# A change to a kernel

A Trainium2 kernel in raw Bass. Each change is traced through the code before it is run; then its result is given, and at the end why.

## The inputs

From the reference program:

~~~python
kernel_name = 'mk_gnn_resnorm_d1_gnn_r16_9d0d69'
_drawn_inputs = setup_inputs
def setup_inputs(seed: int=0):
    np.random.seed(seed)
    _w = jnp.asarray
    def _rec_inputs():
        import jax
        import jax.numpy as jnp
        _gk = jax.random.key(seed)
        x = -0.0003713 + 1 * jax.random.normal(jax.random.fold_in(_gk, 1), (6250, 256), jnp.float32)
        src = jax.random.randint(jax.random.fold_in(_gk, 2), (100000,), 0, 6250, jnp.int32)
        dst = jax.random.randint(jax.random.fold_in(_gk, 3), (100000,), 0, 6250, jnp.int32)
        _o = jnp.argsort(dst, stable=True)
        src = src[_o]
        dst = dst[_o]
        return (x, src, dst)
    x, src, dst = _rec_inputs()
    def _L0_gnn_setup():
        import jax, jax.numpy as jnp
        import numpy as np
        N_NODES = 3125
        def _gcn_layer(h_in, W, b, src, dst, norm_edge, n_nodes):
            h = h_in @ W
            msg = h[src] * norm_edge[:, None]
            agg = jax.ops.segment_sum(msg, dst, num_segments=n_nodes)
            return agg + b
        key = jax.random.key(seed)
        ks = jax.random.split(key, 8)
        n, c_in, c_out = (N_NODES, 256, 256)
        hid = 2 * c_out
        E = 50000
        x = jax.random.normal(ks[0], (n, c_in), dtype=jnp.float32)
        edge_index = jax.random.randint(ks[1], (2, E), 0, n, dtype=jnp.int64)
        def glorot(k, fan_in, fan_out):
            s = jnp.sqrt(6.0 / (fan_in + fan_out)).astype(jnp.float32)
            return jax.random.uniform(k, (fan_in, fan_out), jnp.float32, -s, s)
        return {'x': x, 'edge_index': edge_index, 'W1': glorot(ks[2], c_in, hid), 'b1': jnp.zeros((hid,), jnp.float32), 'W2': glorot(ks[3], hid, hid), 'b2': jnp.zeros((hid,), jnp.float32), 'W3': glorot(ks[4], hid, c_out), 'b3': jnp.zeros((c_out,), jnp.float32)}
    _L0_gnn_all = _L0_gnn_setup()
    _L0_gnn_in = {k: v for k, v in _L0_gnn_all.items() if k in ('W1', 'b1', 'W2', 'b2', 'W3', 'b3')}
    del _L0_gnn_all
    return {'x': x, 'src': src, 'dst': dst, 'L0_gnn_W1': _L0_gnn_in['W1'], 'L0_gnn_b1': _L0_gnn_in['b1'], 'L0_gnn_W2': _L0_gnn_in['W2'], 'L0_gnn_b2': _L0_gnn_in['b2'], 'L0_gnn_W3': _L0_gnn_in['W3'], 'L0_gnn_b3': _L0_gnn_in['b3']}
def setup_inputs(seed=0):
    import zlib
    import numpy as np
    out = dict(_drawn_inputs(seed))
    spreads = {'L0_gnn_b1': (0.0, 0.267), 'L0_gnn_b2': (0.0, 0.1), 'L0_gnn_b3': (0.0, 0.1)}
    factors = {'L0_gnn_W1': 8.0}
    for name, (base, spread) in spreads.items():
        noise = np.random.default_rng([zlib.crc32(name.encode()), seed]).standard_normal(out[name].shape)
        drawn = base * np.exp(spread * noise) if base else spread * noise
        out[name] = jnp.asarray(drawn.astype(out[name].dtype))
    for name, factor in factors.items():
        out[name] = (out[name] * factor).astype(out[name].dtype)
    return out
~~~

## The kernel

This version passes the check below. Parts that the changes do not touch are left out, as marked.

~~~python
from contextlib import ExitStack
import concourse.bass as bass
from concourse import mybir
from concourse.alu_op_type import AluOpType as ALU
F32 = mybir.dt.float32
BF16 = mybir.dt.bfloat16
I32 = mybir.dt.int32
ACT = mybir.ActivationFunctionType
AX = mybir.AxisListType
P = 128
SLOTS = 18
FRONT = 9
GROUPS = [range(0, 1), range(1, 3), range(3, 6), range(6, 9), range(9, 12), range(12, 15), range(15, 18)]
SURE = 16
STAY = 12
USED = 4
ORDER = [*range(0, SURE - 1), *range(SURE, SLOTS), SURE - 1]
HOT_DVE = 32
HOT_ACT = 4
HALF = 64
SIDE = 4
HOT = HOT_DVE + HOT_ACT
LAST_PLACES = [(1, 2, 4), (3, 5, 5), (5, 9, 12)]
BIG = 1 << 20
DENSE_1 = 10
DENSE = 24
QUAD = 4
PARTS = 3
NONE = 255
PAIRS = 8
PIECES = [(0, 13), (13, 25), (25, 37), (37, 49)]
LN_EPS = 1e-5
def gnn_program(nc, x, src, dst, W1, b1, W2, b2, W3, b3, out):
    N, C = x.shape
    E = src.shape[0]
    HID = W1.shape[1]
    T = -(-N // P)
    LAST = N - (T - 1) * P
    CH = -(-E // P)
    RA = -(-CH // P)
    COLS = RA * P
    WHOLE = E // P
    REST = E - WHOLE * P
    SWEEP = -(-CH // SLOTS)
    HALVES = 2 * T
    LATE = (T - 1) * P
    KC, KH = C // P, HID // P
    WIDTH = [C, HID, C]
    HSTEPS = -(-CH // (2 * HOT))
    XG = 7
    XSTEPS = T // XG
    GATHER = T - DENSE
    CHUNKS = DENSE * P // (P * QUAD)
    SPAN = P * QUAD // HALF
    PER_HALF = HALF // QUAD
    QUADS = T * QUAD
    GATHER_1 = T - DENSE_1
    PER = 3
    MACRO = GATHER_1 - PER * DENSE_1
    WINDOWS = [0, GATHER_1, GATHER_1 + T]
    SHIFTS = [64, 32, 16, 8, 4, 2, 1]
    X_BY = [(0, 1), (0, 2), (1, 1), (0, 3), (1, 2), (0, 4), (1, 3)]
# ... lines 63 to 72 left out
    with ctx:
        def sb(name, shape, dt=F32):
            return ctx.enter_context(nc.sbuf_tensor(name, shape, dt))
        def sem(name):
            return ctx.enter_context(nc.semaphore(name))
        table = [nc.dram_tensor(f"table{i}", (T * P, w), F32).ap() for i, w in enumerate(WIDTH)]
        table_parts = [nc.dram_tensor("table0_parts", (T * P, PARTS * C), BF16).ap(), None,
                       nc.dram_tensor("table2_parts", (T * P, PARTS * C), BF16).ap()]
        places = nc.dram_tensor("places", (SLOTS, P), I32).ap()
        keys = nc.dram_tensor("keys", (COLS, P), I32).ap()
        built = nc.dram_tensor("built", (DENSE * P, T * P), BF16).ap()
# ... lines 84 to 109 left out
        HOT_WORDS = (HALF + HALVES) * HOT_DVE // 2
        works = made_tiles[:, :].bitcast(F32)
        work = [works[:, i * HOT_WORDS:(i + 1) * HOT_WORDS] for i in range(2)]
        ASIDE = 5
# ... lines 114 to 128 left out
        before = work[0][:, COLS:COLS + (T + 1) * RA].rearrange("p (t a) -> p t a", a=RA)
# ... lines 130 to 192 left out
        hT = sb("hT", [P, HID])
        made = sb("made", [P, HID])
        res = sb("res", [P, C])
        res_d, y3_d = agg[:, C:2 * C], aggT[:, 0:C]
# ... lines 197 to 201 left out
        ps_acc = ctx.enter_context(nc.psum_tensor("ps_acc", [P, HID], F32))
        ps_T = ctx.enter_context(nc.psum_tensor("ps_T", [P, HID], F32))
        ps_h = ctx.enter_context(nc.psum_tensor("ps_h", [P, 512], F32))
        ps_o = ctx.enter_context(nc.psum_tensor("ps_o", [P, HID], F32))
        ps_e = [ctx.enter_context(nc.psum_tensor(f"ps_e{i}", [P, 512], F32)) for i in range(2)]
        ps_d = ctx.enter_context(nc.psum_tensor("ps_d", [P, 512], F32))
        ps_l = ctx.enter_context(nc.psum_tensor("ps_l", [P, 512], F32))
# ... lines 209 to 278 left out
        o_done = sem("o_done")
        made_ready = sem("made_ready")
        made_free = sem("made_free")
        stored = sem("stored")
        y_step = sem("y_step")
        var_ready = sem("var_ready")
# ... lines 285 to 308 left out
        part_ready = sem("part_ready")
        parts_stored = sem("parts_stored")
        x_split = sem("x_split")
        x_parts_stored = sem("x_parts_stored")
# ... lines 313 to 319 left out
        X_UNITS = [(47 - 2 * i, 2, False) for i in range(22)] + [(3, 2, True), (1, 2, True), (0, 1, True)]
        X_DONE = [0, 0, 2, 5, 9, 15, 21, len(X_UNITS)]
        assert T == 49 and ASIDE == 5 and len(X_DONE) <= MACRO
        block = ctx.enter_context(nc.Block())
        def nth(phase, t):
            return phase * T + t
        def nth_of_windows(phase, t):
            return WINDOWS[phase] + t
        def flow_of_dense(k):
            return MACRO + PER + (PER + 1) * k
        def flow_in(m, b):
            return flow_of_dense(m - 1) + (b if b > 0 else -1)
        def tile_of_dense(k):
            return GATHER_1 - 1 + k
        def flow_of_last():
            return T - 2
        SIXES = (DENSE - DENSE_1) // 2
        def place_of(q, layer_1):
            if layer_1:
                return q + DENSE - DENSE_1 - 1
            return DENSE - 1 if isinstance(q, int) and q == DENSE_1 else q - DENSE_1 - 1
        def nth_window(phase, t, per, w):
            return (phase * T + t) * per + w
        def of_gather(t):
            return 2 * t - 1
        def of_dense(j):
            return 2 * j + 2
        @block.sync
        def _(sp):
            def edge_loads(to, of, shift, edges_in):
                cut = [(RA - 1) * P * P + shift, WHOLE * P + shift]
                q = WHOLE - (RA - 1) * P
                sp.dma_start(to[:, 0:RA - 1, :],
                             of[shift:cut[0]].rearrange("(a q p) -> q a p", q=P, p=P)).then_inc(edges_in, 16)
                sp.dma_start(to[0:q, RA - 1, :],
                             of[cut[0]:cut[1]].rearrange("(q p) -> q p", p=P)).then_inc(edges_in, 16)
                sp.dma_start(to[q:q + 1, RA - 1, 0:REST - shift],
                             of[cut[1]:E].rearrange("(q p) -> q p", q=1)).then_inc(edges_in, 16)
            sp.sem_inc(made_free, 1)
            sp.sem_inc(y3_free, 1)
            sp.sem_inc(y3_d_free, 1)
            for of in range(2):
                sp.sem_inc(tile_stored[of], 16 * len(PIECES))
            sp.wait_ge(cleared, 1)
            edge_loads(raw_dst, dst, 0, dst_in)
            sp.wait_ge(cleared, 2)
            edge_loads(raw_src, src, 0, src_in)
            sp.wait_ge(cleared, 3)
            edge_loads(raw_next, dst, 1, next_in)
            sp.wait_ge(cleared, 4)
            for g in range(XSTEPS):
                lo_t, hi_t = g * XG, (g + 1) * XG
                n = hi_t - lo_t - (g == XSTEPS - 1)
                sp.dma_start(xs[:, lo_t:lo_t + n, :],
                             x[lo_t * P:(lo_t + n) * P, :].rearrange("(t p) c -> p t c", p=P)).then_inc(x_in, 16)
            sp.dma_start(xs[0:LAST, T - 1, :], x[(T - 1) * P:N, :]).then_inc(x_in, 16)
            sp.wait_ge(place_done, 1)
            sp.dma_start(places[:, :], place[:, :]).then_inc(place_out, 16)
            sp.wait_ge(place_out, 16)
            sp.dma_start(src_wide, places.rearrange("(a k) p -> a k p", a=1).broadcast_to([P, SLOTS, P])).then_inc(wide_in, 16)
            sp.wait_ge(keys_made, 1)
            sp.dma_start(keys.rearrange("(a q) p -> q a p", q=P), raw_src).then_inc(keys_out, 16)
            for g in range(XSTEPS):
                by, nth_of = X_BY[g]
                sp.wait_ge(x_scaled[by], nth_of)
                sp.dma_start(table[0][g * XG * P:(g + 1) * XG * P, :].rearrange("(t p) c -> p t c", p=P),
                             xs[:, g * XG:(g + 1) * XG, :]).then_inc(table0_out, 16)
            def phases(per):
                for phase in range(3):
                    width = WIDTH[phase]
                    if phase == 0:
                        sp.wait_ge(table0_out, 16 * XSTEPS)
                    else:
                        sp.wait_ge(stored, 16 * T * phase)
                    def own_rows(t, n=None):
                        if n is None:
                            n = nth(phase, t) if per > 1 else nth_of_windows(phase, t)
                        sp.wait_ge(acc_used, n + 1)
                        if per == 1:
                            sp.wait_ge(slots_used, USED * n + 3)
                        sp.dma_start(acc[:, 0:width], table[phase][bass.ds(t * P, P), :]).then_inc(own_in, 16)
                    def store(t, s):
                        sp.wait_ge(made_ready, s + 1)
                        w = WIDTH[phase + 1]
                        sp.dma_start(table[phase + 1][bass.ds(t * P, P), :], made[:, 0:w]).then_inc(stored, 16)
                        sp.wait_ge(stored, 16 * s + 16)
                        sp.sem_inc(made_free, 1)
                    def store_built(q, j, of, piece):
                        sp.wait_ge(self_added, q + 1)
                        lo_h, hi_h = PIECES[piece]
                        sp.dma_start(built[bass.ds(j * P, P), lo_h * P:hi_h * P],
                                     making[of][:, lo_h:hi_h, :].rearrange("p h d -> p (h d)")).then_inc(tile_stored[of], 16)
                    def store_parts(t):
                        sp.wait_ge(part_ready, t + 1)
                        sp.dma_start(table_parts[2][bass.ds(t * P, P), :],
                                     parts[:, bass.ds(t, 1), :, :].rearrange("p a i c -> p (a i c)")).then_inc(parts_stored, 16)
                    def store_x_parts(u):
                        t, n, _ = X_UNITS[u]
                        sp.wait_ge(x_split, u + 1)
                        sp.dma_start(table_parts[0][t * P:(t + n) * P, :].rearrange("(t p) c -> p t c", p=P),
                                     parts[:, t:t + n, :, :].rearrange("p t i c -> p t (i c)")).then_inc(x_parts_stored, 16)
                    def residual(t, n, before):
                        if before is not None:
                            sp.wait_ge(y_step, 2 * before + 1)
                        sp.dma_start(res[0:n, :], x[bass.ds(t * P, n), :]).then_inc(res_in, 16)
                    def result(t, n):
                        sp.wait_ge(y_ready, t + 1)
                        sp.dma_start(out[bass.ds(t * P, n), :], y3[0:n, :]).then_inc(y_stored, 16)
                        sp.wait_ge(y_stored, 16 * t + 16)
                        sp.sem_inc(y3_free, 1)
                    def dense_residual(j, n, first=False):
                        if not first:
                            sp.wait_ge(y_step, 2 * of_dense(j - 1) + 1)
                        sp.dma_start(res_d[0:n, :], x[bass.ds((GATHER + j) * P, n), :]).then_inc(res_d_in, 16)
                    def dense_result(j, n):
                        sp.wait_ge(y_d_ready, j + 1)
                        sp.dma_start(out[bass.ds((GATHER + j) * P, n), :], y3_d[0:n, :]).then_inc(y_d_stored, 16)
                        sp.wait_ge(y_d_stored, 16 * j + 16)
                        sp.sem_inc(y3_d_free, 1)
                    def rows_and_store(t, s, *pieces, n=None):
                        before = t - 1 if n is None else n - 1
                        own_rows(t, n)
                        if pieces:
                            store_built(*pieces)
                        store(before, s)
                        if pieces:
                            store_built(*pieces[0:3], pieces[3] + 1)
                    def macro(m, of):
# ... lines 448 to 460 left out
                    own_rows(0)
                    if phase < 2 and per > 1:
                        with sp.Fori(1, T) as t:
                            rows_and_store(t, nth(phase, t - 1))
                        store(T - 1, nth(phase, T - 1))
                    elif phase == 0:
                        rows_and_store(1, 0)
                        for t in range(2, len(X_DONE)):
                            rows_and_store(t, t - 1)
                            for u in range(X_DONE[t - 1], X_DONE[t]):
                                store_x_parts(u)
                        with sp.Fori(len(X_DONE), MACRO) as t:
                            rows_and_store(t, t - 1)
                        macro(0, 0)
                        with sp.Fori(0, DENSE_1 // 2 - 1) as i:
                            for u in range(2):
                                macro(2 * i + u + 1, 1 - u)
                        macro(DENSE_1 - 1, 1)
                        store(tile_of_dense(DENSE_1 - 1), flow_of_last())
                        store(T - 1, T - 1)
                    elif phase == 1:
                        rows_and_store(1, nth(1, 0))
                        rows_and_store(2, nth(1, 1))
                        store_parts(0)
                        def three(i, u):
                            q = DENSE_1 + 2 * i + u
                            for b in range(3):
                                t = 6 * i + 3 * u + b + 3
                                own_rows(t)
                                for piece in ((0, 1), (2,), (3,))[b]:
                                    store_built(q, place_of(q, False), u, piece)
                                store(t - 1, nth(1, t - 1))
                                store_parts(t - 2)
                        for u in range(2):
                            three(0, u)
                        with sp.Fori(1, SIXES) as i:
                            for u in range(2):
                                three(i, u)
                        with sp.Fori(6 * SIXES + 3, T) as t:
                            rows_and_store(t, nth(1, t - 1))
                            store_parts(t - 2)
                        store_parts(T - 2)
                        store(T - 1, nth(1, T - 1))
                        store_parts(T - 1)
                    elif per > 1:
                        residual(0, P, None)
                        with sp.Fori(1, T - 1) as t:
                            own_rows(t)
                            residual(t, P, t - 1)
                            result(t - 1, P)
                        own_rows(T - 1)
                        residual(T - 1, LAST, T - 2)
                        result(T - 2, P)
                        result(T - 1, LAST)
                    else:
                        residual(0, P, None)
                        own_rows(1)
                        residual(1, P, 0)
                        dense_residual(0, P, True)
                        result(0, P)
                        with sp.Fori(2, GATHER - 1) as t:
                            result(t - 1, P)
                            dense_result(t - 2, P)
                            own_rows(t)
                            residual(t, P, of_gather(t - 1))
                            dense_residual(t - 1, P)
                        own_rows(GATHER - 1)
                        residual(GATHER - 1, P, of_gather(GATHER - 2))
                        dense_residual(DENSE - 1, LAST)
                        result(GATHER - 2, P)
                        dense_result(DENSE - 2, P)
                        result(GATHER - 1, P)
                        dense_result(DENSE - 1, LAST)
                sp.wait_ge(stored, 16 * 2 * T)
                if per > 1:
                    sp.wait_ge(y_stored, 16 * T)
                else:
                    sp.wait_ge(y_stored, 16 * GATHER)
                    sp.wait_ge(y_d_stored, 16 * DENSE)
                    sp.wait_ge(parts_stored, 16 * T)
                    sp.wait_ge(x_parts_stored, 16 * len(X_UNITS))
            sp.wait_ge(control_done, 1)
            general = sp.value_load(general_i[0:1, 0:1], min_val=0, max_val=1)
            with sp.If(general == 0):
                phases(1)
            with sp.Else():
                phases(SWEEP)
        @block.gpsimd
        def _(pool):
# ... lines 550 to 563 left out
            def gather(phase, k, of, nodes=T * P, in_parts=False):
                to, its = rows_of[phase][:, k, 0:WIDTH[phase]], table[phase]
                if in_parts:
                    to, its = rows_parts[:, k, :], table_parts[phase]
                g = next(i for i, s in enumerate(GROUPS) if k in s)
                pool.indirect_dma_start(
                    out=to, out_offset=None, in_=its[0:nodes, :],
                    in_offset=bass.IndirectOffsetOnAxis(ap=idx[:, of, k:k + 1], axis=0)).then_inc(landed[g], 16)
            def gather_if(need, phase, k, of, at_least, in_parts):
                g = next(i for i, s in enumerate(GROUPS) if k in s)
                with pool.If(need >= at_least):
                    gather(phase, k, of, in_parts=in_parts)
                with pool.Else():
                    pool.inc_swdge_sem([landed[g]], [16])
# ... lines 578 to 605 left out
            def one_window():
                for phase in range(3):
# ... lines 608 to 610 left out
                    else:
                        pool.wait_ge(stored, 16 * (T * phase - 1))
                        if phase == 2:
                            pool.wait_ge(parts_stored, 16 * (T - 1))
                        pool.sem_inc(pool_step, 1)
                        window(phase, nth_of_windows(phase, 0), WINDOWS[phase] % 2, None, LATE, phase == 2)
                        pool.wait_ge(stored, 16 * T * phase)
                        if phase == 2:
                            pool.wait_ge(parts_stored, 16 * T)
                        pool.sem_inc(pool_step, 1)
                    def two(i):
                        for u in range(2):
                            t = 2 * i + u + 1
                            need = pool.value_load(need_i[0:1, bass.ds(t, 1)], min_val=0, max_val=99)
                            window(phase, nth_of_windows(phase, t), (WINDOWS[phase] + u + 1) % 2, need,
                                   in_parts=phase == 2 or phase == 0 and first_parts)
# ... lines 627 to 647 left out
            def sweeps():
                for phase in range(3):
                    if phase == 0:
                        pool.wait_ge(table0_out, 16 * XSTEPS)
                    else:
                        pool.wait_ge(stored, 16 * T * phase)
                    pool.sem_inc(pool_step, 1)
                    if phase == 0:
# ... lines 656 to 667 left out
        def _(v_):
            v = nc.vector
            done = [0]
            def step(ins):
                done[0] += 1
                ins.then_inc(dve, 1)
                v_.wait_ge(dve, done[0])
# ... lines 675 to 703 left out
            with v_.Fori(0, HSTEPS) as i:
                for b in range(2):
                    v_.wait_ge(hot_used, 2 * i + b + 1)
                    c0 = (2 * i + b) * HOT
                    def aside(of, wide):
                        return of[:, bass.ds(c0, HOT_DVE)].rearrange("p (k c) -> p k c", c=SIDE).unsqueeze(2).broadcast_to(
                            [P, HOT_DVE // SIDE, wide, SIDE])
                    v.tensor_tensor(hot_v[b][:, :, 0:HALF, :],
# ... lines 712 to 757 left out
            def indices(base, of):
                v.tensor_copy(idx[:, of, :], srcT[:, bass.ds(base, SLOTS)]).then_inc(idx_ready, 1)
            def prepare(n, t, base, part, to=sel):
                if not isinstance(n, int) or n > 0:
                    if part == 0:
                        v_.wait_ge(slots_used, n * USED - 1)
                    else:
                        v_.wait_ge(opened, n + 1)
                k = part * FRONT
                v.scalar_tensor_tensor(to[:, k:k + FRONT, :],
                                       numbers.unsqueeze(1).broadcast_to([P, FRONT, P]),
                                       firsts[:, bass.ds(t, 1)],
                                       dstT[:, bass.ds(base + k, FRONT)].unsqueeze(2).broadcast_to([P, FRONT, P]),
                                       ALU.add, ALU.is_equal).then_inc((front_ready, back_ready)[part], 1)
            v.tensor_scalar(tile_i[:, :], srcT[:, 0:SLOTS], P.bit_length() - 1, None, ALU.arith_shift_right)
# ... lines 773 to 811 left out
            def early_and_late():
                v.tensor_tensor(late_hot, late_ids[:, :].unsqueeze(1).broadcast_to([P, SLOTS, P]),
                                srcT[:, 0:SLOTS].unsqueeze(2).broadcast_to([P, SLOTS, P]), ALU.is_equal)
                v.tensor_tensor(first_hot, few[:, :].unsqueeze(1).broadcast_to([P, SLOTS, P]),
                                dstT[:, 0:SLOTS].unsqueeze(2).broadcast_to([P, SLOTS, P]), ALU.is_equal).then_inc(late_made, 1)
                v.tensor_scalar(keep[:, :], srcT[:, 0:SLOTS], LATE, None, ALU.is_lt)
                step(v.tensor_scalar(above[:, 0, :], dstT[:, 0:SLOTS], 1, None, ALU.add))
                v.tensor_tensor(early_src[:, :], srcT[:, 0:SLOTS], keep[:, :], ALU.mult)
                step(v.tensor_tensor(above[:, 1, :], above[:, 0, :], keep[:, :], ALU.mult))
                step(v.tensor_scalar(early_dst[:, :], above[:, 1, :], 1, None, ALU.subtract))
            def prepare_early(n, part, to=sel):
                if part == 0:
                    v_.wait_ge(slots_used, n * USED - 1)
                else:
                    v_.wait_ge(window_done, n)
                k = part * FRONT
                v.tensor_tensor(to[:, k:k + FRONT, :], numbers.unsqueeze(1).broadcast_to([P, FRONT, P]),
                                early_dst[:, k:k + FRONT].unsqueeze(2).broadcast_to([P, FRONT, P]),
                                ALU.is_equal).then_inc((front_ready, back_ready)[part], 1)
            def take_sum(phase, n, tile, first, ps=ps_acc):
                v_.wait_ge(window_done, n + 1)
                if first:
                    v_.wait_ge(own_in, 16 * (tile + 1))
                w = WIDTH[phase]
                v.tensor_tensor(acc[:, 0:w], ps[:, 0:w], acc[:, 0:w], ALU.add).then_inc(sum_taken, 1)
            def normalize(acc_, t, used, used_to, res_, res_in_, n, seq, y3_, y3_free_, ready):
                v.scalar_tensor_tensor(y1[:, :], acc_, dinv[:, bass.ds(t, 1)], b3b[:, :], ALU.mult, ALU.add).then_inc(used, 1)
                v_.wait_ge(used, used_to)
                v_.wait_ge(res_in_, 16 * (n + 1))
# ... lines 841 to 851 left out
            def finish(t, taken, used_to, seq):
                v_.wait_ge(sum_taken, taken)
                normalize(acc[:, 0:C], t, acc_used, used_to, res[:, :], res_in, t, seq, y3[:, :], y3_free, y_ready)
            def finish_dense(j, into, seq):
                v_.wait_ge(dense_piece, len(PIECES) * (j + 1))
                normalize(ps_dense[into], GATHER + j, dense_taken, j + 3, res_d, res_d_in, j, seq, y3_d, y3_d_free, y_d_ready)
            def add_self(q, j, of):
                v_.wait_ge(pair_kept, 2 * PAIRS * (q + 1) + 2)
                its = making[of][:, bass.ds(GATHER + j, 1), :].rearrange("p a d -> p (a d)")
                v.tensor_tensor(its, its, ident[:, :], ALU.add).then_inc(self_added, 1)
            def split_x(units):
                for t, n, aside in units:
                    whole = x_aside[:, t:t + n, :] if aside else xs[:, t:t + n, :]
                    top, mid, low = (parts[:, t:t + n, i, :] for i in range(PARTS))
                    step(v.tensor_copy(top, whole))
                    step(v.scalar_tensor_tensor(ps_x[:, 0:n, :], whole, 1.0, top, ALU.mult, ALU.subtract))
                    step(v.tensor_copy(mid, ps_x[:, 0:n, :]))
                    step(v.tensor_tensor(low, ps_x[:, 0:n, :], mid, ALU.subtract))
                    v_.sem_inc(x_split, 1)
            def split(t):
                v_.wait_ge(made_ready, nth(1, t) + 1)
                top, mid, low = (parts[:, bass.ds(t, 1), i, :].rearrange("p a c -> p (a c)") for i in range(PARTS))
                v.tensor_scalar(top, ps_o[:, 0:C], dinv[:, bass.ds(t, 1)], None, ALU.mult).then_inc(split_step, 1)
                v_.wait_ge(split_step, 2 * t + 1)
                v.scalar_tensor_tensor(ps_split, ps_o[:, 0:C], dinv[:, bass.ds(t, 1)], top,
                                       ALU.mult, ALU.subtract).then_inc(o_split, 1)
                v_.wait_ge(o_split, t + 2)
                v.tensor_copy(mid, ps_split).then_inc(split_step, 1)
                v_.wait_ge(split_step, 2 * t + 2)
                v.tensor_tensor(low, ps_split, mid, ALU.subtract).then_inc(part_ready, 1)
            def shift_words():
                v_.wait_ge(kw_in, 16 * 2 * CHUNKS)
                for i, far in enumerate(SHIFTS):
                    n = P + far - 1
                    step(v.copy_predicated(kw[:, :, 0:n], bits[:, i, :].unsqueeze(2).broadcast_to([P, CHUNKS, n]),
                                           kw[:, :, far:far + n]))
            def make_keys():
                few_c = few[:, :].unsqueeze(1).broadcast_to([P, CHUNKS, P])
                fill_c = fill_i[:, :].unsqueeze(2).broadcast_to([P, CHUNKS, P])
                v.tensor_scalar(key_i, kw[:, :, 0:P], 7, NONE, ALU.arith_shift_right, ALU.bitwise_and)
                step(v.tensor_tensor(kw[:, :, P:2 * P], few_c, fill_c, ALU.is_ge))
                step(v.scalar_tensor_tensor(key_f, kw[:, :, P:2 * P], float(NONE), key_i, ALU.mult, ALU.max))
                step(v.tensor_scalar(kw[:, :, 0:P], kw[:, :, 0:P], P - 1, None, ALU.bitwise_and))
                v.tensor_copy(kw_f[:, :, P:2 * P], kw[:, :, 0:P]).then_inc(key_ready, 1)
            def one_hots(i, half_tile):
                v_.wait_ge(pair_built, PAIRS * i + 1)
                at = bass.ds(half_tile * PER_HALF, PER_HALF)
                v.tensor_tensor(hot_j, j_numbers.unsqueeze(1).broadcast_to([P, PER_HALF, QUADS]),
                                lo[:, at].unsqueeze(2).broadcast_to([P, PER_HALF, QUADS]), ALU.is_equal)
                v.tensor_tensor(hot_l, numbers.unsqueeze(1).broadcast_to([P, PER_HALF, P]),
                                hi[:, at].unsqueeze(2).broadcast_to([P, PER_HALF, P]), ALU.is_equal).then_inc(hots_ready, 1)
            def base_of(t):
                return v_.value_load(base_i[0:1, bass.ds(t, 1)], min_val=0, max_val=CH - 1)
            def one_window():
                def steady(phase, t, odd, hots=None, whole=None, units=None, last=False, in_parts=False, tile=None, next_tile=None):
# ... lines 907 to 923 left out
                def to_next(phase):
                    n = nth_of_windows(phase + 1, 0)
                    base = base_of(1)
                    prepare_early(n, 0, sel_parts if phase == 1 else sel)
                    take_sum(phase, n - 1, n - 1, True, ps_sums[(n - 1) % 2] if phase > 0 else ps_acc)
                    indices(base, 1 - WINDOWS[phase + 1] % 2)
                    prepare_early(n, 1, sel_parts if phase == 1 else sel)
# ... lines 931 to 952 left out
                def macro(m, of, odd, build=True):
                    for b in range(PER):
                        part = b - (PER - 2)
                        hots = (2 * (m + 1) + part, 2 * place_of(m + 1, True) + part) if build and part >= 0 else None
                        steady(0, MACRO + PER * m + b, (MACRO + PER * odd + b) % 2, hots,
                               (m, place_of(m, True), of) if b == 0 else None, last=not build and b == PER - 1, in_parts=True,
                               tile=T - 1 if not build and b == PER - 1 else None,
                               next_tile=T - 1 if not build and b == PER - 2 else None)
# ... lines 961 to 966 left out
                def six(i, first=False):
                    for b in range(6):
                        u, part = divmod(b, 3)
                        q = DENSE_1 + 2 * i + u
                        t = 6 * i + b + 1
                        steady(1, t, (WINDOWS[1] + b + 1) % 2,
                               (2 * q + part, 2 * place_of(q, False) + part) if part < 2 else None,
                               (q, place_of(q, False), u) if part == 2 else None)
                        if not first or b > 0:
                            split(t - 2)
# ... lines 977 to 990 left out
                def finish_gathered(t, seq):
                    n = nth_of_windows(2, t)
                    finish(t, n + 2, n + 2, seq)
                steady(2, 1, (WINDOWS[2] + 1) % 2)
                finish_gathered(0, 0)
                def pair(t, into, last=False):
                    steady(2, t, (WINDOWS[2] + into) % 2, last=last)
                    finish_gathered(t - 1, of_gather(t - 1))
                    finish_dense(t - 2, into, of_dense(t - 2))
# ... lines 1000 to 1010 left out
                    def one(w, first, prepared=False):
                        n = nth_window(phase, t, SWEEP, w)
                        if not prepared:
                            indices(w * SLOTS, 0)
                            prepare(n, t, w * SLOTS, 0)
                            prepare(n, t, w * SLOTS, 1)
                        v_.wait_ge(sum_taken, n + 1)
                        take_sum(phase, n, tile, first)
# ... lines 1019 to 1033 left out
        def _(act):
# ... lines 1035 to 1050 left out
            with act.Fori(0, HSTEPS) as i:
                for b in range(2):
# ... lines 1053 to 1055 left out
                    for c in range(HOT_ACT):
                        nc.scalar.activation(away[:, b, c, 0:HALF], steps_f[:, 0:HALF], ACT.Abs, bias=lo[:, bass.ds(c0 + c, 1)], scale=-1.0)
                        last = nc.scalar.activation(away[:, b, c, HALF:], steps_f[:, 0:HALVES], ACT.Abs,
                                                    bias=hi[:, bass.ds(c0 + c, 1)], scale=-1.0)
                    last.then_inc(away_done, 1)
                    act.wait_ge(away_done, 2 * i + b + 1)
# ... lines 1062 to 1071 left out
                    ins.then_inc(x_scaled[1], 1)
            for a in range(1, RA):
                act.wait_ge(src_turned, a + 1)
                nc.scalar.activation(srcT[:, a * P:(a + 1) * P], ps_e[a % 2][:, 0:P], ACT.Copy).then_inc(src_kept, 1)
            act.wait_ge(src_dinv_done, 1)
            for k in range(FRONT, SLOTS):
                for g, group in enumerate(GROUPS):
                    if k == group[0]:
                        act.wait_ge(landed[g], 16 * len(group))
                ins = nc.scalar.activation(rows[:, k, 0:C], rows[:, k, 0:C], ACT.Copy, scale=src_dinv[:, k:k + 1])
            ins.then_inc(back_scaled, 1)
            act.sem_inc(acc_used, 1)
            act.sem_inc(pair_kept, 2)
            act.wait_ge(weights_in, 16 * 6)
            def scale(phase, t, n, s, per):
                w = WIDTH[phase]
                act.wait_ge(sum_taken, (n + 1) * per + 1)
                act.sem_inc(act_step, 1)
                nc.scalar.activation(agg[:, 0:w], acc[:, 0:w], ACT.Copy, scale=dinv[:, bass.ds(t, 1)]).then_inc(agg_ready, 1)
                act.wait_ge(agg_ready, s + 1)
                act.sem_inc(acc_used, 1)
            def scale_dense(k, s):
                act.wait_ge(dense_1_done, k + 1)
                act.sem_inc(act_step, 1)
                nc.scalar.activation(agg_1, ps_dense_1, ACT.Copy, scale=dinv[:, bass.ds(tile_of_dense(k), 1)]).then_inc(agg_ready, 1)
                act.wait_ge(agg_ready, s + 1)
                act.sem_inc(dense_1_free, 1)
            def relu_T(ps, bias, m):
                nc.scalar.activation(hT[:, m * P:(m + 1) * P], ps, ACT.Relu,
                                     bias=bias[:, m:m + 1]).then_inc(hT_ready, 1)
            def keep_aggT(s, to, at):
                act.wait_ge(turned, s + 1)
                nc.scalar.activation(to, ps_T[:, at:at + C], ACT.Copy).then_inc(aggT_ready, 1)
            def relus(s):
                act.wait_ge(h_done, s + 1)
                for m in range(KH):
                    relu_T(ps_h[:, m * P:(m + 1) * P], b1T, m)
            def make(phase, t, s):
                w = WIDTH[phase + 1]
                act.wait_ge(o_done, s + 1)
                act.wait_ge(made_free, s + 1)
                act.sem_inc(act_step, 1)
                nc.scalar.activation(made[:, 0:w], ps_o[:, 0:w], ACT.Copy, scale=dinv[:, bass.ds(t, 1)]).then_inc(made_ready, 1)
            def tile(phase, t, n, s, per, built_half=None):
                scale(phase, t, n, s, per)
                def keep(*gs):
                    if built_half is not None:
                        keep_pairs(*built_half, range(*gs))
                keep(0, PAIRS // 2)
                if phase == 0:
                    keep_aggT(s, aggT[:, 0:C], 0)
                    keep(PAIRS // 2, PAIRS)
                    relus(s)
                else:
                    act.wait_ge(turned, s + 1)
                    for m in range(KH):
                        relu_T(ps_T[:, m * P:(m + 1) * P], b2T, m)
                    keep(PAIRS // 2, PAIRS)
                make(phase, t, s)
            def keep_keys():
                for i, bank in enumerate(key_banks):
                    act.wait_ge(key_turned, i + 1)
                    for c in range(PAIRS // 2):
                        to, at = divmod(i * PAIRS // 2 + c, CHUNKS)
                        ins = nc.scalar.activation((lo, hi)[to][:, at * P:(at + 1) * P], bank[:, c * P:(c + 1) * P], ACT.Copy)
                    ins.then_inc(key_kept, 1)
            def keep_pairs(i, turn, of, part, gs):
                for g in gs:
                    act.wait_ge(pair_built, PAIRS * i + g + 2)
                    if g == 0 and part == 0:
                        act.wait_ge(tile_stored[of], 16 * len(PIECES) * (turn + 1))
                        act.sem_inc(act_step, 1)
                    at = part * HALF + 2 * QUAD * g
                    nc.scalar.activation(making[of][:, :, at:at + 2 * QUAD].rearrange("p h (b d) -> p h b d", b=2),
                                         built_banks[g % 2][:, 0:2 * QUADS].rearrange("p (b h d) -> p h b d", b=2, d=QUAD),
                                         ACT.Copy).then_inc(pair_kept, 1)
            def load_blocks(j, into, piece):
                lo_h, hi_h = PIECES[piece]
                act.dma_start(blocks[into][:, lo_h:hi_h, :].rearrange("p h d -> p (h d)"),
                              built[bass.ds(j * P, P), lo_h * P:hi_h * P]).then_inc(blocks_in[into], 16)
            def deviation(t):
                act.wait_ge(var_ready, 2 * t + 1)
                nc.scalar.activation(sd[:, :], mv[:, 1:2], ACT.Sqrt, bias=eps[:, 0:1]).then_inc(sd_ready, 1)
            def one_window():
                with act.Fori(0, 3) as t:
                    tile(0, t, t, t, 1)
                keep_keys()
# ... lines 1159 to 1163 left out
                def first_macro():
                    for b in range(PER):
                        t = MACRO - 1 + b
                        part = b - (PER - 2)
                        tile(0, t, t, t, 1, (2 + part, 0, 1, part) if part >= 0 else None)
# ... lines 1169 to 1228 left out
                def two(j, more):
                    for into in range(2):
                        for piece in range(len(PIECES)):
                            if more:
                                act.wait_ge(dense_piece, len(PIECES) * (j + into) + piece + 1)
                                load_blocks(j + into + 2, into, piece)
                        deviation(of_gather(j + into + 1))
                        deviation(of_dense(j + into))
# ... lines 1237 to 1239 left out
            def sweeps():
                for phase in range(2):
                    with act.Fori(0, T) as t:
                        tile(phase, t, nth(phase, t), nth(phase, t), SWEEP)
                with act.Fori(0, T) as t:
                    deviation(t)
# ... lines 1246 to 1252 left out
        def _(pe):
# ... lines 1254 to 1261 left out
            def turn_edges(of, floated, turned_, kept, blocks):
                pe.wait_ge(floated, 1)
                for a in blocks:
                    if a >= 2:
                        pe.wait_ge(kept, a - 1)
                    nc.tensor.transpose(ps_e[a % 2][:, 0:P], of[:, a * P:(a + 1) * P], ident[:, :]).then_inc(turned_, 1)
# ... lines 1268 to 1275 left out
                    def add(place, tile):
                        return mm(ps_d[0:HALF, 0:HALVES], place, tile, start=False, stop=False, skip_group_check=True)
# ... lines 1278 to 1310 left out
            def add_slot(to, phase, k, first, in_parts, start, stop):
                if in_parts:
                    row = rows_parts[:, k, :] if first is None else first
                    for i in range(PARTS):
                        ins = mm(to[:, 0:C], sel_parts[:, k, :], row[:, i * C:(i + 1) * C], start=start and i == 0,
                                 stop=stop and i == PARTS - 1)
                    return ins
                w = WIDTH[phase]
                return mm(to[:, 0:w], sel[:, k, :], rows_of[phase][:, k, 0:w] if first is None else first,
                          start=start, stop=stop)
# ... lines 1321 to 1344 left out
            def turn(phase, s, of=agg, at=0):
                pe.wait_ge(agg_ready, s + 1)
                for m in range(WIDTH[phase] // P):
                    ins = nc.tensor.transpose(ps_T[:, at + m * P:at + (m + 1) * P], of[:, m * P:(m + 1) * P], ident[:, :])
                ins.then_inc(turned, 1)
            def hidden(s, of=aggT):
                pe.wait_ge(aggT_ready, s + 1)
                for m in range(KH):
                    for k in range(KC):
                        ins = mm(ps_h[:, m * P:(m + 1) * P], w1[:, k, m * P:(m + 1) * P], of[:, k * P:(k + 1) * P],
                                 start=(k == 0), stop=(k == KC - 1))
                ins.then_inc(h_done, 1)
            def product(phase, s, split_before=None):
                w = WIDTH[phase + 1]
                wt = w2 if phase == 0 else w3
                for m in range(KH):
                    pe.wait_ge(hT_ready, KH * s + m + 1)
                    if m == 0 and split_before is not None:
                        pe.wait_ge(o_split, split_before + 1)
                    ins = mm(ps_o[:, 0:w], hT[:, m * P:(m + 1) * P], wt[:, m, :], start=(m == 0), stop=(m == KH - 1))
                ins.then_inc(o_done, 1)
            def turn_keys():
                pe.wait_ge(key_ready, 1)
                for i in range(2 * CHUNKS):
                    bank, at = divmod(i, PAIRS // 2)
                    of, c = divmod(i, CHUNKS)
                    if at == 0 and bank == 2:
                        pe.wait_ge(key_kept, 1)
                    ins = nc.tensor.transpose(key_banks[bank][:, at * P:(at + 1) * P],
                                              key_f[:, c, :] if of == 0 else kw_f[:, c, P:2 * P], ident[:, :])
                    if at == PAIRS // 2 - 1:
                        ins.then_inc(key_turned, 1)
            def build(i, g):
                if g == 0:
                    pe.wait_ge(hots_ready, i + 1)
                pe.wait_ge(pair_kept, PAIRS * i + g + 1)
                for b in range(2):
                    ins = mm(built_banks[g % 2][:, b * QUADS:(b + 1) * QUADS], hot_l[:, 2 * g + b, :], hot_j[:, 2 * g + b, :],
                             start=True, stop=True)
                ins.then_inc(pair_built, 1)
            def dense(i, into, hs):
                j = 2 * i + into
                for h in hs:
                    if h == 0:
                        pe.wait_ge(blocks_in[into], 16 * len(PIECES) * (i + 1))
                        pe.wait_ge(dense_taken, j + 1)
                    counts_of = blocks[into][:, h, :]
                    for i in range(PARTS):
                        ins = mm(ps_dense[into], counts_of, parts[:, h, i, :], start=(h == 0 and i == 0),
                                 stop=(h == T - 1 and i == PARTS - 1))
                    if h in [hi_h - 1 for _, hi_h in PIECES]:
                        ins.then_inc(dense_piece, 1)
            def dense_1(k, of, hs):
                for h in hs:
                    if h == 0:
                        pe.wait_ge(self_added, k + 1)
                        pe.wait_ge(x_parts, 1)
                        pe.wait_ge(dense_1_free, k + 1)
                    for i in range(PARTS):
                        ins = mm(ps_dense_1, making[of][:, h, :], parts[:, h, i, :], start=(h == 0 and i == 0),
                                 stop=(h == T - 1 and i == PARTS - 1))
                    if h == T - 1:
                        ins.then_inc(dense_1_done, 1)
            def one_window():
                def steady(phase, t, places, beside=None, s=None, ps=None, in_parts=False, afresh=False, tile=None):
                    n = nth_of_windows(phase, t)
                    if s is None:
                        s = nth(phase, t - 1)
                    need = pe.value_load(need_i[0:1, bass.ds(t if tile is None else tile, 1)], min_val=0, max_val=99)
                    if afresh:
                        first = rows_parts[:, 0, :]
                    else:
                        at = pe.value_load(slot0_i[0:1, bass.ds(t, 1)], min_val=0, max_val=SLOTS - 1)
                        its = rows_parts if in_parts else rows_of[phase][:, :, 0:WIDTH[phase]]
                        first = its[:, bass.ds(at, 1), :].rearrange("p a w -> p (a w)")
                    at_turn, at_hidden, at_product = places
                    slots(phase, n, ORDER[0:at_turn], first, None, beside, ps, in_parts)
# ... lines 1422 to 1430 left out
                def building(i, start=1):
                    def beside(k):
                        at = ORDER.index(k)
                        if start <= at < start + PAIRS:
                            build(i, at - start)
                    return beside
                def with_dense(i, into):
                    def beside(k):
                        at = ORDER.index(k)
                        dense(i, into, range(at * T // SLOTS, (at + 1) * T // SLOTS))
                    return beside
                def first_window(phase):
                    n = nth_of_windows(phase, 0)
                    ps = ps_sums[n % 2]
                    slots(phase, n, ORDER[:-1], rows_parts[:, 0, :] if phase == 2 else rows_of[phase][:, 0, 0:WIDTH[phase]], ps=ps,
                          in_parts=phase == 2)
                    pe.wait_ge(made_ready, nth(phase, 0))
                    mm(ps[:, 0:WIDTH[phase]], late[:, :], made[:, 0:WIDTH[phase]], start=False, stop=False)
                    slots(phase, n, ORDER[-1:], None, ps=ps, in_parts=phase == 2)
                PLACES = [(5, 9, 12), (5, 9, SLOTS)]
# ... lines 1451 to 1462 left out
                DENSE_CUTS, LAST_CUTS = [0, 11, 29, T], [0, 18, T, T]
# ... lines 1464 to 1502 left out
                def six(i):
                    for b in range(6):
                        u, part = divmod(b, 3)
                        steady(1, 6 * i + b + 1, PLACES[1],
                               building(2 * (DENSE_1 + 2 * i + u) + part) if part < 2 else None,
                               ps=ps_sums[(WINDOWS[1] + b + 1) % 2])
# ... lines 1509 to 1524 left out
            def sweeps():
                def rest(phase, t, w0):
                    with pe.Fori(w0, SWEEP) as w:
                        slots(phase, nth_window(phase, t, SWEEP, w), ORDER, rows_of[phase][:, 0, 0:WIDTH[phase]])
                    if phase < 2:
                        turn(phase, nth(phase, t))
                        if phase == 0:
                            hidden(nth(phase, t))
                        product(phase, nth(phase, t))
# ... lines 1534 to 1547 left out
_INS = ['x', 'src', 'dst', 'L0_gnn_W1', 'L0_gnn_b1', 'L0_gnn_W2', 'L0_gnn_b2', 'L0_gnn_W3', 'L0_gnn_b3']
def kernel(**inputs):
# ... lines 1550 to 1555 left out
    for name in _INS:
        a = _np.ascontiguousarray(inputs[name])
        arrays[f"in_{name}_dram"] = a
        args.append(nc.dram_tensor(f"in_{name}_dram", a.shape, _mybir.dt.from_np(a.dtype), kind="ExternalInput").ap())
    out = nc.dram_tensor("out_0_dram", inputs["x"].shape, _mybir.dt.float32, kind="ExternalOutput").ap()
# ... lines 1561 to 1564 left out
~~~

## The check

Each version is built for the chip and then run in the instruction-level simulator with its race detector on. The run must end, and the outputs must be finite and agree with the reference within bounds. A version can fail by a data race, a semaphore race, a deadlock, NaN or inf, wrong values, a read of memory that it has not written, or a refusal by the build. The simulator fills memory that was never written with NaN and refuses most reads of bytes that still belong to an earlier tile. The race detector takes semaphore waits and drains, with what follows from them, as order. Queue order serves between TensorE's matmuls and transposes, except in the row-tile case below; on another engine it does not order a compute instruction's write after an earlier compute instruction's read, whatever the distance. It also counts as data races, when nothing orders them, two engines on one PSUM bank and 32-partition quadrant, reads included; two matmuls from different row tiles of one tiling mode into one bank and quadrant; and two Pool instructions in which different Q7 cores both read or both write the same 16 partitions, the cores being counted from each operand's start partition. A wait on an engine's compute instruction covers its earlier compute instructions. Most reads of SBUF or PSUM bytes last written under another tensor's name are refused, padding included.

## Change 1, to the kernel above

~~~diff
--- before.py
+++ after.py
@@ -399,9 +399,6 @@
                             sp.wait_ge(slots_used, USED * n + 3)
                         sp.dma_start(acc[:, 0:width], table[phase][bass.ds(t * P, P), :]).then_inc(own_in, 16)
                     def store(t, s):
-                        sp.wait_ge(made_ready, s + 1)
-                        w = WIDTH[phase + 1]
-                        sp.dma_start(table[phase + 1][bass.ds(t * P, P), :], made[:, 0:w]).then_inc(stored, 16)
                         sp.wait_ge(stored, 16 * s + 16)
                         sp.sem_inc(made_free, 1)
                     def store_built(q, j, of, piece):
@@ -1112,6 +1109,8 @@
                 act.wait_ge(made_free, s + 1)
                 act.sem_inc(act_step, 1)
                 nc.scalar.activation(made[:, 0:w], ps_o[:, 0:w], ACT.Copy, scale=dinv[:, bass.ds(t, 1)]).then_inc(made_ready, 1)
+                act.wait_ge(made_ready, s + 1)
+                act.dma_start(table[phase + 1][bass.ds(t * P, P), :], made[:, 0:w]).then_inc(stored, 16)
             def tile(phase, t, n, s, per, built_half=None):
                 scale(phase, t, n, s, per)
                 def keep(*gs):
~~~

### Trace

1. The diff, hunk by hunk.
- Hunk 1, `store(t, s)` on SP: removes `sp.wait_ge(made_ready, s + 1)`, `w = ...` and the DMA `made[:, 0:w]` to `table[phase + 1]`. It keeps `sp.wait_ge(stored, 16 * s + 16)` and `sp.sem_inc(made_free, 1)`.
- Hunk 2, `make(phase, t, s)` on ACT: after the activation into `made`, adds `act.wait_ge(made_ready, s + 1)` and the same DMA with `.then_inc(stored, 16)`. It touches `made`, `table[1]`, `table[2]`, `made_ready`, `stored`.

2. Legality. `make` defines `w = WIDTH[phase + 1]`: 512 in phase 0, 256 in phase 1. `made` and `table` are both F32, so there is no cast. The Trainium skill, "DMA: Bandwidth & Descriptors", states that ACT issues plain hardware-generated DMAs as SP does. `load_blocks` already has `act.dma_start` with a `bass.ds(j * P, P)` row offset. The destination [128, w] matches the source. No memory is added.

3. Does the DMA read `made` before the activation lands? Only `make` increments `made_ready`, once per s, attached to the activation. s = 0 waits for 1, s = 30 for 31, s = 97 for 98. Activation s + 1 follows the wait on ACT, so exactly the first s + 1 increments meet it. The new wait closes this read.

4. Can activation s + 1 overwrite `made` under DMA s? It waits `made_free >= s + 2`. SP gives 1 at the start and one per `store`, after `stored >= 16 * s + 16`. For s = 0: stored 16, then made_free 2. For s = 96: stored 1552, then made_free 98. The chain DMA, SP wait, `made_free`, ACT wait is intact.

5. Two DMAs in flight on `stored`? The same skill page warns that a later DMA's early completions can fill the count. DMA s + 1 issues after activation s + 1, which follows `made_free >= s + 2`, which follows the full 16(s + 1). At most one is in flight. Totals: 784 after phase 0 and 1568 after phase 1, equal to `16 * 2 * T`. The Pool waits `16 * (T * phase - 1)` = 768 and 1552 name the same stores as before.

6. Does ACT's `t` name the row block SP wrote? `make` scales by `dinv[:, bass.ds(t, 1)]`, the degree factor of the tile being produced, and the DMA now uses that same `t`.
- Sweeps: ACT calls `tile(phase, t, nth(phase, t), nth(phase, t), SWEEP)`; SP paired tile t - 1 with `nth(phase, t - 1)`. These agree.
- One window, phase 0 start: `tile(0, t, t, t, 1)` against `rows_and_store(t, t - 1)`, tile equal to s. `first_macro` has tiles 8, 9, 10 with MACRO = 39 - 30 = 9.
- Dense tiles: `scale_dense` uses `tile_of_dense(k)` = 38 + k; SP stored tile 47 at s = 47 and tile 48 at s = 48. `flow_of_dense(9)` = 48 disagrees with `flow_of_last()` = 47; the last dense tile has its own call and `next_tile=T - 1` on VectorE, so 47 is the value printed for it.
- Phase 1: SP pairs tile t - 1 with `nth(1, t - 1)`, and `split(t)` uses `dinv` at t after `made_ready >= nth(1, t) + 1`.
The ACT callers of `make` in the macro part and phase 1, and SP's `macro`, are left out. In the printed lines, the tile passed to `make` is the node tile.

7. What went with the removed SP wait? SP knew `made_ready >= s + 1` there. It now waits `stored >= 16 * s + 16`, which follows the DMA, which follows ACT's wait on `made_ready`. Everything SP issues after `store` inherits at least that order. `acc` loads keep `acc_used`, `store_built` keeps `self_added`, `store_parts` keeps `part_ready`.

8. Are table accesses ordered? Tile rows are written once per phase. Readers of `table[phase + 1]` wait on `stored`: SP with `16 * T * phase`, Pool likewise. The first Pool window reads rows below LATE = 6144 after 768, which needs the last store to be tile 48, as `store(T - 1, T - 1)` and `late` in `first_window` have it. That matmul reads `made` beside the DMA; both are reads of SBUF.

9. Deadlock? ACT's new wait depends only on its own preceding activation. SP's wait on `stored` depends on `make` s, as the removed wait did, and the DMA no longer sits behind `own_rows` or `store_built`. The store only comes earlier. Among ACT's neighbours after it, `scale` and `keep_keys` write `agg`, `lo`, `hi`, not `made`. SP's final `stored` wait covers the last DMA.

10. Forecast. No fault follows from the printed lines. The riskiest new access is the ACT-issued read of `made`, closed before by `act.wait_ge(made_ready, s + 1)` and after by `act.wait_ge(made_free, s + 1)` of the next tile. The residual risks are the tile indices in callers left out and register use in ACT's loops. The version should pass.

Verdict before the run: it passes the check (chance of passing: 88 in 100).

### Result

The version failed with a semaphore race.

~~~text
SemaphoreRace: SP (I-930) increments semaphore 199:parts_stored from 768 to 784 and is not ordered after Pool (I-2403)'s wait for it >= 768, which can be met by SP (I-922) (incremented it to 752), SP (I-926) (incremented it to 768) and also by SP (I-926) (incremented it to 768) and this update: on hardware the wait may pass after either.
~~~

## Trying a fix

The message sets three SP increments of `parts_stored` against Pool's `16 * (T - 1)` = 768 wait: `store_parts(46)` reaches 752, `store_parts(T - 2)` 768, `store_parts(T - 1)` 784. The last must follow the Pool wait or the increments it counts. Before, `store(T - 1, ...)` issued its DMA on SP behind the first two, so SP's `stored` wait also covered them. Hunk 1 moved that DMA to ACT, so `stored` no longer covers SP's own transfers; step 7 overlooked this. `part_ready` does not cover the increment to 768. The last store needs SP to see 768 first. A wait there suffices; one inside `store_parts` would constrain every tile. The printed `own_in` and `tile_stored` reuse is ordered through their consumers (`acc_used`, `pair_kept`, `self_added`).

~~~diff
--- before.py
+++ after.py
@@ -499,4 +499,5 @@
                         store_parts(T - 2)
                         store(T - 1, nth(1, T - 1))
+                        sp.wait_ge(parts_stored, 16 * (T - 1))
                         store_parts(T - 1)
                     elif per > 1:
~~~

SP sees all 48 earlier parts stores complete before it issues the 49th, so the increment to 784 follows every increment that Pool's 768 wait counts. The new wait needs only transfers already issued on SP, so it adds no deadlock, and it has no uncounted increment beside it. The remaining risk is another completion, likely `x_parts_stored` or `tile_stored`, whose waits in left-out lines relied on the same SP queue order. Chance of passing: 84 in 100.

The patched version passed the check.

The pass confirms that the missing order on `parts_stored` was the fault; the patched version was not run on a chip. The patch cures it: the last parts store starts after the earlier 48 have landed. The forecast's `x_parts_stored` and `tile_stored` risk, partly a guess at left-out lines, did not show. The DMA stays on ACT.

## Why change 1 failed

SP's wait on `stored` likely protected the old order (not run separately): the store's DMA stood on SP between the last two parts stores.

A chip is exposed too. The Trainium skill, "DMA: Bandwidth & Descriptors", states that a later DMA's early engine completions can fill a shared count, so Pool could gather stale `table_parts[2]` rows.

The trace in hindsight. Step 7 stopped short: "Everything SP issues after `store` inherits at least that order" holds for `made_ready`, and "`store_parts` keeps `part_ready`" is true, but the step listed only the removed `made_ready` wait. It did not ask what the kept wait on `stored` had covered on SP's queue. `part_ready` guards the source of a parts DMA, not the completion of the one before.

Step 5 put the shared-count question to `stored` alone. Step 8 examined Pool's wait on `stored` and passed over the adjacent `pool.wait_ge(parts_stored, 16 * (T - 1))`, a wait short of the total. The printed tail `store_parts(T - 2)`, `store(T - 1, nth(1, T - 1))`, `store_parts(T - 1)` has no SP wait on `parts_stored` between the two parts DMAs, which showed the fault once the store's DMA was gone from SP.

Step 10's "No fault follows from the printed lines" is therefore false. The counts in steps 3 to 5 hold.

To carry over. When a DMA whose completion its queue waits for is moved to another engine's queue, list the other DMAs issued on the old queue before and after that wait. For each of their semaphores, check every wait below the final total for a later DMA whose increment is now ordered neither after that wait nor after the increments that it counts.
